# A change to a kernel

A Trainium2 kernel in raw Bass. Each change is traced through the code before it is run; then its result is given, and at the end why.

## The inputs

From the reference program:

~~~python
kernel_name = 'mk_sandwich_d2_jaxref_r8_7ec8b8'
~~~

The reference program's inputs, by name, type and shape:

~~~text
L0_attn_x: float32 [16, 256, 128]
L0_attn_in_proj_w: float32 [128, 512]
L0_attn_conv_w: float32 [256, 4]
L0_attn_conv_b: float32 [256]
L0_attn_x_proj_w: float32 [256, 40]
L0_attn_dt_proj_w: float32 [8, 256]
L0_attn_dt_proj_b: float32 [256]
L0_attn_A_log: float32 [256, 16]
L0_attn_D_param: float32 [256]
L0_attn_out_proj_w: float32 [256, 128]
L0_ffn_wq: float32 [128, 128]
L0_ffn_bq: float32 [128]
L0_ffn_wk: float32 [128, 128]
L0_ffn_bk: float32 [128]
L0_ffn_wv: float32 [128, 128]
L0_ffn_bv: float32 [128]
L0_ffn_wo: float32 [128, 128]
L0_ffn_bo: float32 [128]
L0_ffn_ln1_g: float32 [128]
L0_ffn_ln1_b: float32 [128]
L0_ffn_ln2_g: float32 [128]
L0_ffn_ln2_b: float32 [128]
L0_ffn_wr: float32 [128, 8]
L0_ffn_w1: float32 [8, 128, 512]
L0_ffn_b1: float32 [8, 512]
L0_ffn_w2: float32 [8, 512, 128]
L0_ffn_b2: float32 [8, 128]
L1_attn_W_qkv: float32 [128, 384]
L1_attn_b_qkv: float32 [384]
L1_attn_W_out: float32 [128, 128]
L1_attn_b_out: float32 [128]
L1_ffn_wqkv: float32 [2, 128, 1536]
L1_ffn_q_scale: float32 [2, 64]
L1_ffn_k_scale: float32 [2, 64]
L1_ffn_wo: float32 [2, 512, 128]
L1_ffn_ln_g: float32 [2, 128]
L1_ffn_ln_b: float32 [2, 128]
L1_ffn_w1: float32 [2, 128, 682]
L1_ffn_b1: float32 [2, 682]
L1_ffn_w2: float32 [2, 341, 128]
L1_ffn_b2: float32 [2, 128]
~~~

## The kernel

This version passes the check below. Parts that the changes do not touch are left out, as marked.

~~~python
from contextlib import ExitStack
import numpy as np
import concourse.bass as bass
from concourse import mybir
F32 = mybir.dt.float32
BF16 = mybir.dt.bfloat16
I32, U32 = mybir.dt.int32, mybir.dt.uint32
ALU = mybir.AluOpType
ACT = mybir.ActivationFunctionType
AX = mybir.AxisListType
P = 128
NB, T, C = 16, 256, 128
# ... lines 13 to 15 left out
NE, CAP, PIVOT = 8, NTOK // 4, NTOK
LIST, NPAIR, FILL = 2 * NTOK, 2 * NTOK, 8
NFILL = 2 * CAP // (P * FILL)
def at_least(eng, sem, value):
    if not isinstance(value, int) or value > 0:
        eng.wait_ge(sem, value)
class Steps:
    def __init__(self, eng, sem, per=0):
        self.eng, self.sem, self.per, self.n, self.base = eng, sem, per, 0, 0
# ... lines 25 to 38 left out
    def sb(self, name, shape, dt=F32):
        return self.ctx.enter_context(self.nc.sbuf_tensor(f"{self.tag}_{name}", shape, dt))
    def ps(self, name, shape=(P, 512), dt=F32):
        return self.ctx.enter_context(self.nc.psum_tensor(f"{self.tag}_ps_{name}", list(shape), dt))
    def sem(self, name):
        self.sems.append(self.signals.enter_context(self.nc.semaphore(f"{self.tag}_{name}")))
        return self.sems[-1]
# ... lines 46 to 52 left out
    for sem in sems:
# ... lines 54 to 120 left out
def rotary_tables():
# ... lines 122 to 129 left out
    sign = np.where(np.arange(64) < 32, -1.0, 1.0).astype(f)
    cos, sin = np.cos(freqs.astype(f)), np.sin(freqs.astype(f)) * sign
# ... lines 132 to 142 stand in the diff
    for n in range(2):
        qs, ks = a["L1_ffn_q_scale"][n], a["L1_ffn_k_scale"][n]
        row = np.stack([v for s in (qs, ks) for v in (s, np.concatenate([s[32:], s[:32]]))])
# ... lines 146 to 163 left out
def phase_mamba(nc, w, after, signals, x_dram, x1_dram, slot_dram, y_dram, rows_dram):
    NG, GT, NCH, SQ = 8, 512, 4, 2
    NS, H, KC = 16, 2, 4
    AHEAD, NP, RING = 2, NS // 2, 4
    xv = x_dram.rearrange("(g c p) n -> g p c n", c=NCH, p=P)
    ov = x1_dram.rearrange("(g c p) n -> g p c n", c=NCH, p=P)
    with ExitStack() as ctx:
        m = Arena(nc, ctx, "m", signals)
        ident = m.sb("ident", [P, P])
# ... lines 173 to 389 left out
                def project(g, p):
                    pe.wait_ge(u_sb, 2 * g + 2)
                    for h in range(H):
                        last = pe.matmul(pr[0:104, :], xp_w[:, h, :], u[p][:, h, :], start=(h == 0), stop=(h == 1))
                    last.then_inc(bc_mm, 1)
# ... lines 395 to 754 left out
        self.ident = tile("ident", [P, P], "ident")
# ... lines 756 to 766 left out
        self.off, self.wqkv, self.bqk = flat[:, 0:128], flat[:, 128:512], flat[:, 512:768]
# ... lines 768 to 773 left out
        for dst, src in self.sources:
            sp.dma_start(dst[:], src).then_inc(self.arrived, 16)
    def load_windows(self, sp):
        for dst, src in self.win_sources:
# ... lines 778 to 789 left out
        for dst, src in self.sources:
            sp.dma_start(dst[:], src).then_inc(self.arrived, 16)
def phase_attention(nc, t, experts, old, signals, w, xa_dram, qk_dram, slot_dram):
    NH, HD, G, J, HP = 16, 8, 4, 4, 32
    NCH = T // P
# ... lines 795 to 798 left out
        ident, wq, wk, bq, bk, wv, wo, bv, bo, wr = t.ident, t.wq, t.wk, t.bq, t.bk, t.wv, t.wo, t.bv, t.bo, t.wr
# ... lines 800 to 808 left out
        hT = m.sb("hT", [P, T])
        qk = [m.sb(f"qk{i}", [P, 2, T]) for i in range(2)]
        heads = [m.sb(f"heads{i}", [P, G, 2, T]) for i in range(2)]
        qT, kT = ([x[:, :, i, :] for x in heads] for i in range(2))
# ... lines 813 to 828 left out
        mask, before, place = (m.sb(n, [P, NCH, 2, NE]) for n in ("mask", "before", "place"))
# ... lines 830 to 832 left out
        o_ps = m.ps("o_ps", (P, G, T))
# ... lines 834 to 841 left out
        hn_rd, hT_mm, hT_sb = m.sem("hn_rd"), m.sem("hT_mm"), m.sem("hT_sb")
        qk_mm, qk_sb, v_mm, v_sb = (m.sem(n) for n in ("qk_mm", "qk_sb", "v_mm", "v_sb"))
# ... lines 844 to 846 left out
        s2_mm, exp_rd, pv_mm, oT_sb = m.sem("s2_mm"), m.sem("exp_rd"), m.sem("pv_mm"), m.sem("oT_sb")
# ... lines 848 to 850 left out
        top_s, mask_rd, count_mm, place_s, dest_rd = (m.sem(n) for n in ("top_s", "mask_rd", "count_mm", "place_s", "dest_rd"))
# ... lines 852 to 981 left out
                def maxima(b, g):
                    pe.wait_ge(max_rd, 8 * b + 2 * g + 2)
                    for c in range(NCH):
                        last = pe.transpose(flat[MBANK[g]][:, c * P:(c + 1) * P], mpad[:, c, g, :], ident[:, :])
                    last.then_inc(m_mm, 1)
# ... lines 987 to 1010 left out
                def project(b):
                    pe.wait_ge(o2_sb, b + 1)
                    for c in range(NCH):
                        last = pe.matmul(flat[1][:, c * P:(c + 1) * P], oT2[:, c * P:(c + 1) * P], wo[:, :],
                                         start=True, stop=True)
                    last.then_inc(wo_mm, 1)
# ... lines 1017 to 1134 left out
                def exps(b, t):
                    act.wait_ge(s2_mm, 8 * b + t + 1)
                    at_least(act, pv_mm, 8 * b + t - 1)
                    nc.scalar.activation(pt[t % 2][:, :, :], s2[:, :, :], ACT.Exp).then_inc(exp_rd, 1)
# ... lines 1139 to 1260 left out
                def residual(b, p, stored):
                    dve.wait_ge(wo_mm, b + 1)
                    at_least(dve, xa_out[p], stored)
                    src = flat[1][:, 0:T].rearrange("p (c n) -> p c n", c=NCH)
                    out.mark(dve.tensor_tensor(ob[:, :, :], src, bo[:, :].unsqueeze(1).to_broadcast([P, NCH, C]), ALU.add))
                    out.settle()
                    dve.tensor_tensor(xa[p][:, :, :], ob[:, :, :], xn[:, bass.ds(b * NCH, NCH), :], ALU.add).then_inc(xa_rd, 1)
# ... lines 1268 to 1411 left out
def phase_experts(nc, t, weights, old, signals, x1_dram, xa_dram, slot_dram, y_dram, x2_dram):
    FD, NF = 512, 4
    NG, GT, NCH = 8, 512, 4
    NC = NTOK // P
    ys_out, x2_out = t.ys_out, t.x2_out
    NT, NBUF = NE * CAP // GT, len(ys_out)
# ... lines 1418 to 1421 left out
    with ExitStack() as ctx:
# ... lines 1423 to 1425 left out
        ident, expert_id, pivot, ln_g, ln_b = t.ident, t.expert_id, t.pivot, t.g2, t.b2
# ... lines 1427 to 1443 left out
        ve, rstd, shift = ([m.sb(f"{n}{i}", [P, NCH]) for i in range(2)] for n in ("ve", "rstd", "shift"))
# ... lines 1445 to 1455 left out
        with nc.Block() as block:
            @block.sync
            def _(sp):
# ... lines 1459 to 1481 left out
                TAIL = WTOK - P
# ... lines 1483 to 1521 left out
                def output(n, f):
                    pe.wait_ge(relu_rd, NF * n + f + 1)
                    if f == 0:
                        at_least(pe, yT_sb, n - 1)
                    last = pe.matmul(y_ps[n % 2][:, :], w2[:, n // 2, f, :], hr[n % 2][:, f, :],
                                     start=(f == 0), stop=(f == NF - 1))
                    if f == NF - 1:
                        last.then_inc(y_mm, 1)
# ... lines 1530 to 1571 left out
                def weigh(g):
                    act.wait_ge(yy_in[g], 32)
                    for c in range(NCH):
                        ins = nc.scalar.mul(yy[:, g, 0, c, :], yy[:, g, 0, c, :], gate[:, g * NCH + c, 0:1])
                    ins.then_inc(weighed, 1)
# ... lines 1577 to 1681 left out
                def residual(g):
                    dve.wait_ge(rn_rd, g + 1)
                    dve.tensor_tensor(yy[:, g, 1, :, :], yy[:, g, 1, :, :], x1[:, g * NCH:(g + 1) * NCH, :],
                                      ALU.add).then_inc(x2_rd, 1)
# ... lines 1686 to 1695 left out
WIN, HOP, NWIN = 32, 16, 8
WTOK = HOP * (NWIN - 1) + WIN
def phase_windows(nc, resident, old, signals, x2_dram, x3_dram, r_dram, t):
    NT, TAIL, HD = 18, WTOK - P, 8
    NG, SQ, NCH = NB // 2, 2, 4
    xv, ov, rv = (d.rearrange("(g p c) n -> g p c n", c=NCH, p=P) for d in (x2_dram, x3_dram, r_dram))
    with ExitStack() as ctx:
        m = Arena(nc, ctx, "w", signals)
        ident, off, wqkv, bqk, bv = resident.ident, resident.off, resident.wqkv, resident.bqk, resident.win_bv
# ... lines 1705 to 1715 left out
        nb, rs = (m.sb(n, [P, 4 * SQ * 2]) for n in ("nb", "rs"))
        ri = m.sb("ri", [P, SQ, 4, 2])
        sc, at, aT = (m.sb(n, [P, 4 * SQ * 2, WIN]) for n in ("sc", "at", "aT"))
# ... lines 1719 to 1727 left out
        s_ps = [s_all[:, i, :] for i in range(4)]
        t_ps = [m.ps(f"t{i}") for i in range(2)]
        o_ps, y_ps = m.ps("o"), m.ps("y")
# ... lines 1731 to 1733 left out
        v_mm, v_sb, qk_mm, qk_sb = (m.sem(n) for n in ("v_mm", "v_sb", "qk_mm", "qk_sb"))
        s_mm, sc_rd, nb_rd, sub_rd, ex_rd, aT_rd, pv_mm = (
            m.sem(n) for n in ("s_mm", "sc_rd", "nb_rd", "sub_rd", "ex_rd", "aT_rd", "pv_mm"))
# ... lines 1737 to 1744 left out
        with nc.Block() as block:
# ... lines 1746 to 1841 left out
                def project(g):
                    pe.wait_ge(oT_rd, g + 1)
                    at_least(pe, y_rd, g)
                    if g == 0:
                        pe.wait_ge(wx_in, 16)
                    for h in range(4):
                        last = pe.matmul(y_ps[:, :], oT[g % 2][:, h, :, :].rearrange("p k d -> p (k d)"), wx[:, h, :], start=(h == 0), stop=(h == 3))
                    last.then_inc(y_mm, 1)
# ... lines 1850 to 1905 left out
                def exps(g):
                    act.wait_ge(sub_rd, g + 1)
                    at_least(act, aT_rd, g)
                    nc.scalar.activation(at[:, :, :], sc[:, :, :], ACT.Exp).then_inc(ex_rd, 1)
# ... lines 1910 to 1924 left out
            def _(dve):
# ... lines 1926 to 1968 left out
                def divide(g):
# ... lines 1970 to 2016 left out
class AttentionSignals:
    def __init__(self, m, n):
        self.rT_mm, self.hT_sb, self.v_mm, self.v_sb = (m.sem(f"{s}{n}") for s in ("rT_mm", "hT_sb", "v_mm", "v_sb"))
        self.qs_rd, self.rink_rd, self.kn_rd, self.top_s = (m.sem(f"{s}{n}") for s in ("qs_rd", "rink_rd", "kn_rd", "top_s"))
        self.x_mm, self.rot_rd, self.sum_rd, self.sq_rd = (
            [m.sem(f"{s}{n}{x}") for x in "qk"] for s in ("x_mm", "rot_rd", "sum_rd", "sq_rd"))
        self.ss_rd, self.sc_rd, self.xT_mm, self.xT_sb = (
            [m.sem(f"{s}{n}{x}") for x in "qk"] for s in ("ss_rd", "sc_rd", "xT_mm", "xT_sb"))
        self.s_mm, self.nb_rd, self.ex_rd, self.ri_s = (m.sem(f"{s}{n}") for s in ("s_mm", "nb_rd", "ex_rd", "ri_s"))
        self.pn_rd, self.pT_mm, self.pT_sb, self.pv_mm = (m.sem(f"{s}{n}") for s in ("pn_rd", "pT_mm", "pT_sb", "pv_mm"))
        self.oT_sb, self.wo_mm, self.res_rd = (m.sem(f"{s}{n}") for s in ("oT_sb", "wo_mm", "res_rd"))
# ... lines 2028 to 2033 left out
class LocalWeights:
    def __init__(self, nc, ctx, w):
        m = Arena(nc, ctx, "t")
        self.x_out = [nc.alloc_semaphore(f"t_x_out{i}") for i in range(2)]
# ... lines 2038 to 2044 stand in the diff
# ... lines 2045 to 2057 left out
    def load(self, sp):
        for dst, src in self.sources:
            sp.dma_start(dst[:], src).then_inc(self.arrived, 16)
    def fetch(self, sp, g, r_dram, x3_dram):
        at_least(sp, self.r_in[g % 2], 16 * (g // 2))
        for sem, dst, src in ((self.r_in[g % 2], self.r, r_dram), (self.x3_in, self.x3, x3_dram)):
            rows_ = src[4 * g * P:4 * (g + 1) * P, :].rearrange("(b c p) n -> p b c n", c=2, p=P)
            sp.dma_start(dst[:, 2 * g:2 * g + 2, :, :], rows_).then_inc(sem, 16)
# ... lines 2066 to 2072 stand in the diff
    def group(x, g):
        return x[:, 2 * g:2 * g + 2, :, :].rearrange("p b c n -> p (b c) n")
# ... lines 2075 to 2081 stand in the diff
        sc = [m.sb(f"sc{i}", [P, NH]) for i in range(2)]
        qs = [m.sb(f"qs{i}", [P, NCH, NH]) for i in range(2)]
# ... lines 2084 to 2095 stand in the diff
        ve, rstd = m.sb("ve", [P, FC]), m.sb("rstd", [P, FC])
# ... lines 2097 to 2105 left out
        qk_ps = m.ps("qk", (P, 2, 512))
        a_ps, o_ps = m.ps("a"), m.ps("o")
        s_ps = [m.ps(f"s{i}") for i in range(2)]
        t_ps = [m.ps(f"t{i}") for i in range(2)]
# ... lines 2110 to 2112 left out
        at = [AttentionSignals(m, n) for n in range(2)]
        ff = [FeedForwardSignals(m, n) for n in range(2)]
        end_s, var2_rd, rstd2_rd = m.sem("end_s"), m.sem("var2_rd"), m.sem("rstd2_rd")
# ... lines 2116 to 2125 stand in the diff
            def _(sp):
# ... lines 2127 to 2129 left out
                def gather(n, g):
                    p, x = g % 2, group(R, g)
                    sp.wait_ge(at[n].res_rd, 4 * (g + 1))
                    if g >= 2:
                        sp.wait_ge(ff[n].hn_rd, g - 1)
# ... lines 2135 to 2151 stand in the diff
                    store(g)
                for p in range(2):
                    sp.wait_ge(out_s[p], 16 * NG // 2)
            @block.gpsimd
# ... lines 2156 to 2166 stand in the diff
                    at_least(pool, l.qs_rd, n)
# ... lines 2168 to 2174 stand in the diff
                    pool.wait_ge(l.ss_rd[K], n + 1)
                    at_least(pool, l.rink_rd, n)
                    nc.gpsimd.tensor_scalar(sc[K][:, :], ss[K][:, :], 1e-24, None, ALU.max).then_inc(l.sc_rd[K], 1)
                    pool.wait_ge(l.sc_rd[K], n + 1)
                    at_least(pool, l.kn_rd, n)
                    nc.gpsimd.tensor_tensor(rink[:, :], sc[K][:, :], mhalf[:, :], ALU.pow).then_inc(l.rink_rd, 1)
# ... lines 2181 to 2204 left out
            def _(pe):
                def transpose_r(n, b):
                    if n == 0:
                        pe.wait_ge(t.r_in[b // 2 % 2], 16 * (b // 4 + 1))
                    else:
                        pe.wait_ge(ff[0].ro_rd, b // 2 + 1)
                    for c in range(NCH):
                        last = pe.transpose(a_ps[:, c * P:(c + 1) * P], R[:, b, c, :], ident[:, :])
                    last.then_inc(at[n].rT_mm, 1)
                def project(n, b, c, x):
                    l, i = at[n], NCH * b + c
# ... lines 2216 to 2225 stand in the diff
                    pe.wait_ge(l.sum_rd[Q], i + 1)
                    pe.wait_ge(l.sq_rd[Q], i + 1)
# ... lines 2228 to 2230 left out
                    last.then_inc(l.xT_mm[Q], 1)
                def turn_k(n, b, c):
                    l = at[n]
                    pe.wait_ge(l.kn_rd, NCH * b + c + 1)
                    for j in range(NP):
                        last = pe.transpose(qk_ps[:, K, j * P:(j + 1) * P],
# ... lines 2237 to 2280 stand in the diff
                    pe.wait_ge(l.oT_sb, NCH * b + c + 1)
                    for j in range(NP):
                        last = pe.matmul(a_ps[:, 0:C], oT[c][:, j, :], t.wo[n][:, j, :], start=(j == 0), stop=(j == NP - 1))
# ... lines 2284 to 2336 stand in the diff
                    at_least(pe, f.fT_sb, g)
# ... lines 2338 to 2356 left out
                def feed(n, g):
                    for k in range(2 * NF):
# ... lines 2359 to 2362 left out
                        if k == 3:
# ... lines 2364 to 2367 left out
                            elif n == 0:
                                turn_k(1, 0, 0)
                            if n == 0 and g == NG - 2:
# ... lines 2371 to 2377 stand in the diff
                project_v(0, 0, 0)
                turn_q(0, 0, 0)
                turn_k(0, 0, 0)
                for n in range(2):
                    pe.wait_ge(at[n].v_sb, 1)
# ... lines 2383 to 2387 left out
                    pe.wait_ge(at[n].v_sb, 2)
                    transpose_r(n, 1)
                    turn_q(n, 0, 1)
                    attend(n, 0, first=True)
                    for b in range(1, NB - 2):
# ... lines 2393 to 2400 stand in the diff
                    weigh(n, NB - 1, U - 1)
                    pe.wait_ge(at[n].res_rd, NCH * (NB - 1) + 1)
# ... lines 2403 to 2413 left out
            def _(act):
# ... lines 2415 to 2424 stand in the diff
                    at_least(act, l.ss_rd[x], i)
                    nc.scalar.activation(sq[x][:, :, :].rearrange("p h d -> p (h d)"), qk_ps[:, x, :],
                                         ACT.Square).then_inc(l.sq_rd[x], 1)
# ... lines 2428 to 2434 stand in the diff
                    if c == 0:
                        at_least(act, l.s_mm, U * (b - 1))
                    nc.scalar.copy(qT[b % 2][:, :, c * P:(c + 1) * P],
                                   qk_ps[:, Q, :].rearrange("p (j t) -> p j t", j=NP)).then_inc(l.xT_sb[Q], 1)
                def k_copy(n, b, c):
                    l = at[n]
                    act.wait_ge(l.xT_mm[K], NCH * b + c + 1)
                    if c == 0:
                        at_least(act, l.s_mm, U * (b - 1))
                    for h in range(2):
                        rows_ = slice(h * HD, (h + 1) * HD)
# ... lines 2446 to 2501 stand in the diff
                    at_least(act, f.h_mm, 2 * NF * (g - 1))
# ... lines 2503 to 2514 left out
                for n in range(2):
                    q_copy(n, 0, 0)
                    if n == 0:
                        act.wait_ge(cleared, CLEARED)
# ... lines 2519 to 2524 left out
                    attend(n, 0, first=True)
                    for b in range(1, NB - 2):
# ... lines 2527 to 2533 stand in the diff
# ... lines 2534 to 2548 left out
            def _(dve):
                dve.memset(mhalf[:, :], -0.5)
                def scale_tables(n):
                    for c in range(NCH):
                        ins = dve.tensor_tensor(t.tab[n][:, c, :, :, :], t.tab[n][:, c, :, :, :], t.scale_row[n][:, :, :, :], ALU.mult)
# ... lines 2554 to 2557 left out
                def rotary(n, b, c, x):
# ... lines 2559 to 2561 left out
                    src = qk_ps[:, x, :].rearrange("p (h d) -> p h d", h=NH)
# ... lines 2563 to 2568 left out
                def rotary_sum(n, b, c, x):
                    l, i = at[n], NCH * b + c
                    dve.wait_ge(l.rot_rd[x], i + 1)
                    dve.tensor_tensor(c1[x][:, :, :], c1[x][:, :, :], c2[x][:, :, :], ALU.add).then_inc(l.sum_rd[x], 1)
                def square_sums(n, b, c, x):
                    l, i = at[n], NCH * b + c
                    dve.wait_ge(l.sq_rd[x], i + 1)
                    at_least(dve, l.sc_rd[x], i)
                    dve.tensor_reduce(ss[x][:, :], sq[x][:, :, :], AX.X, ALU.add).then_inc(l.ss_rd[x], 1)
                def scale_k(n, b, c):
                    l, i = at[n], NCH * b + c
                    dve.wait_ge(l.rink_rd, i + 1)
                    dve.wait_ge(l.sum_rd[K], i + 1)
# ... lines 2582 to 2637 stand in the diff
# ... lines 2638 to 2645 left out
                def norm_apply(n, g):
# ... lines 2647 to 2649 left out
                    for c in range(FC):
                        ins = dve.tensor_scalar(hn[:, c, :], h[g % 2][:, c, :], mv[:, c, 0:1], rstd[:, c:c + 1], ALU.subtract, ALU.mult)
# ... lines 2652 to 2659 left out
                def finish(n, g):
# ... lines 2661 to 2679 left out
                    for c in range(FC):
                        ins = dve.tensor_scalar(on[:, c, :], rn[:, c, :], mv2[:, c, 0:1], rstd2[:, c:c + 1], ALU.subtract, ALU.mult)
# ... lines 2682 to 2780 left out
~~~

## The check

Each version is built for the chip and then run in the instruction-level simulator with its race detector on. The run must end, and the outputs must be finite and agree with the reference within bounds. A version can fail by a data race, a semaphore race, a deadlock, NaN or inf, wrong values, a read of memory that it has not written, or a refusal by the build. The simulator fills memory that was never written with NaN and refuses most reads of bytes that still belong to an earlier tile.

## Change 1, to the kernel above

~~~diff
--- before.py
+++ after.py
@@ -132,11 +132,13 @@
     tab = np.stack([np.stack([cos * scale, sin * scale], 1), np.stack([cos / scale, sin / scale], 1)], 1)
     return np.ascontiguousarray(tab.reshape(2, P, 2, 2, 64).transpose(1, 0, 2, 3, 4).astype(f))
 def layout_local(a):
-    i, j = np.arange(P)[:, None], np.arange(192)[None, :]
-    band = np.where((j >= i) & (j <= i + 64), 0.0, -1e30).astype(np.float32)
+    i, j = np.arange(P)[:, None], np.arange(P)[None, :]
+    first = np.where((j >= i - 64) & (j <= i), 0.0, -1e30)
+    later = np.where((j >= i % 64) & (j <= i % 64 + 64), 0.0, -1e30)
+    band = np.stack([np.stack([x] * 4, 1) for x in (first, later)], 1).astype(np.float32)
     out = {
         "identb": np.eye(P, dtype=np.float32).astype(mybir.dt.np(BF16)),
-        "band": np.ascontiguousarray(np.stack([band, band], 1)).astype(mybir.dt.np(BF16)),
+        "band": np.ascontiguousarray(band).astype(mybir.dt.np(BF16)),
         "rotary": rotary_tables(),
     }
     hid = 341
@@ -2038,7 +2040,7 @@
         self.arrived = nc.alloc_semaphore("t_weights")
         self.r_in, self.x3_in = [nc.alloc_semaphore(f"t_r_in{i}") for i in range(2)], nc.alloc_semaphore("t_x3_in")
         self.ident, self.identb = m.sb("ident", [P, P]), m.sb("identb", [P, P], BF16)
-        self.mask = m.sb("mask", [P, 2, 192], BF16)
+        self.mask = m.sb("mask", [P, 2, 4, P], BF16)
         self.wqkv = [m.sb(f"wqkv{n}", [P, 3 * 512]) for n in range(2)]
         self.wo = [m.sb(f"wo{n}", [P, 4, C]) for n in range(2)]
         self.tab = [m.sb(f"tab{n}", [P, 2, 2, 2, 64]) for n in range(2)]
@@ -2066,7 +2068,9 @@
 def phase_local(nc, t, old, r_dram, x3_dram, out_dram):
     NH, HD, NP, NCH = 8, 64, 4, 2
     INNER = NH * HD
-    U, Q, K = NCH * NP, 0, 1
+    HU, Q, K = 4, 0, 1
+    NU = NH // HU
+    U = NCH * NU
     NG, FC, GT, NF, HC = 8, 4, 512, 3, C // 2
     ov = out_dram.rearrange("(g c p) n -> g p c n", c=FC, p=P)
     ident, identb, mask, R = t.ident, t.identb, t.mask, t.r
@@ -2075,7 +2079,7 @@
     with ExitStack() as ctx:
         m = Arena(nc, ctx, "l")
         mhalf = m.sb("mhalf", [P, NH])
-        hT = m.sb("hT", [P, T + 1])
+        hT = [m.sb(f"hT{i}", [P, T + 1]) for i in range(2)]
         sq = [m.sb(f"sq{i}", [P, NH, HD]) for i in range(2)]
         ss = [m.sb(f"ss{i}", [P, NH]) for i in range(2)]
         rink = m.sb("rink", [P, NH])
@@ -2084,12 +2088,13 @@
         c1, c2 = ([m.sb(f"{n}{i}", [P, NH, HD]) for i in range(2)] for n in ("c1", "c2"))
         qT = [m.sb(f"qT{i}", [P, NP, T]) for i in range(2)]
         kT = [m.sb(f"kT{i}", [P, 2, NP, T]) for i in range(2)]
-        v = [m.sb(f"v{i}", [P, NCH, INNER]) for i in range(4)]
-        top, nbias = m.sb("top", [P, 2]), m.sb("nbias", [P, 2, 2])
-        pe_ = [m.sb(f"pe{i}", [P, 2, 192]) for i in range(2)]
-        rs, ri = m.sb("rs", [P, 2, 2]), m.sb("ri", [P, 2])
-        pn = [m.sb(f"pn{i}", [P, 2, 256]) for i in range(2)]
-        pT = [m.sb(f"pT{i}", [P, 4, P]) for i in range(2)]
+        v = [m.sb(f"v{i}", [P, NCH, INNER]) for i in range(3)]
+        near = [m.sb(f"near{i}", [P, INNER]) for i in range(2)]
+        top, nbias = m.sb("top", [P, HU]), m.sb("nbias", [P, 2, HU])
+        pe_ = [m.sb(f"pe{i}", [P, HU, P]) for i in range(2)]
+        rs, ri = m.sb("rs", [P, 2, HU]), m.sb("ri", [P, HU])
+        pn = [m.sb(f"pn{i}", [P, HU, P]) for i in range(2)]
+        pT = [m.sb(f"pT{i}", [P, HU, P]) for i in range(2)]
         oT = [m.sb(f"oT{i}", [P, NP, P]) for i in range(2)]
         h = [m.sb(f"h{i}", [P, FC, C]) for i in range(2)]
         stat, mv = m.sb("stat", [P, FC, 6]), m.sb("mv", [P, FC, 2])
@@ -2116,10 +2121,10 @@
         out_s = [m.sem(f"out{i}") for i in range(2)]
         moved = [m.sem(f"moved{i}") for i in range(2)]
         MOVES = 3 * 16
-        cleared_h = m.sem("cleared_h")
         m.sems += [t.arrived, t.x3_in] + t.r_in + t.x_out
         cleared = m.sem("cleared")
         CLEARED = 5
+        near_in = m.sem("near_in")
         NW = 16 * len(t.sources)
         with nc.Block() as block:
             @block.sync
@@ -2135,17 +2140,29 @@
                     elif n == 1:
                         sp.wait_ge(ff[0].hn_rd, NG - 1 + g)
                     elif g == 0:
-                        sp.wait_ge(cleared_h, 1)
+                        sp.wait_ge(cleared, 1)
                     sp.dma_start(h[p][:, :, 0:HC], x[:, :, 0:HC]).then_inc(moved[p], 16)
                     sp.dma_start(h[p][1:P, :, HC:], x[0:P - 1, :, HC:]).then_inc(moved[p], 16)
                     sp.dma_start(h[p][0:1, 1::2, HC:], x[P - 1:P, 0::2, HC:]).then_inc(moved[p], 16)
+                def bring_near(n, b):
+                    l, z, k = at[n], b % 3, NB * n + b
+                    sp.wait_ge(l.v_sb, NCH * (b + 1))
+                    at_least(sp, l.pv_mm, U * (b - 1))
+                    if n == 1 and b < 2:
+                        sp.wait_ge(at[0].pv_mm, U * (NB - 1 + b))
+                    at_least(sp, near_in, 32 * k)
+                    sp.dma_start(near[k % 2][0:HD, :], v[z][HD:P, 0, :]).then_inc(near_in, 16)
+                    sp.dma_start(near[k % 2][HD:P, :], v[z][0:HD, 1, :]).then_inc(near_in, 16)
                 def store(g):
                     sp.wait_ge(ff[1].ro_rd, g + 1)
                     sp.dma_start(ov[g], ro[g % 2][:, :, :]).then_inc(out_s[g % 2], 16)
-                for g in range(NG):
-                    gather(0, g)
-                for g in range(3):
-                    gather(1, g)
+                for n in range(2):
+                    for b in range(NB):
+                        bring_near(n, b)
+                        if b in (3, 5):
+                            gather(n, b // 2 - 1)
+                    for g in range(2, NG if n == 0 else 3):
+                        gather(n, g)
                 for g in range(NG):
                     if g + 3 < NG:
                         gather(1, g + 3)
@@ -2156,11 +2173,11 @@
             def _(pool):
                 for i in range(2):
                     last = nc.gpsimd.memset(h[i][0:1, 0::2, HC:], 0.0)
-                last.then_inc(cleared_h, 1)
-                nc.gpsimd.memset(hT[:, 0:1], 0.0).then_inc(cleared, 1)
+                last.then_inc(cleared, 1)
+                for i in range(2):
+                    nc.gpsimd.memset(hT[i][:, 0:1], 0.0).then_inc(cleared, 1)
                 for i in range(2):
                     nc.gpsimd.memset(kT[i][:, :, :, :], 0.0).then_inc(cleared, 1)
-                    nc.gpsimd.memset(pn[i][:, :, 0:HD], 0.0).then_inc(cleared, 1)
                 def query_norms(l, b, c):
                     n = NCH * b + c
                     pool.wait_ge(l.ss_rd[Q], n + 1)
@@ -2168,7 +2185,7 @@
                     nc.gpsimd.tensor_scalar(sc[Q][:, :], ss[Q][:, :], 1e-24, None, ALU.max).then_inc(l.sc_rd[Q], 1)
                     pool.wait_ge(l.sc_rd[Q], n + 1)
                     if c == 0:
-                        at_least(pool, l.ex_rd, 2 * U * (b - 1))
+                        at_least(pool, l.ex_rd, NH * NCH * (b - 1))
                     nc.gpsimd.tensor_tensor(qs[b % 2][:, c, :], sc[Q][:, :], mhalf[:, :], ALU.pow).then_inc(l.qs_rd, 1)
                 def key_norms(l, b, c):
                     n = NCH * b + c
@@ -2216,10 +2233,10 @@
                     if c == 0 and x == (K if b == 0 else Q):
                         pe.wait_ge(l.hT_sb, 2 * (b + 1))
                     at_least(pe, l.xT_sb[x], (x + 1) * i)
-                    pe.matmul(qk_ps[:, x, :], hT[:, c * P:(c + 1) * P], t.wqkv[n][:, x * INNER:(x + 1) * INNER],
+                    pe.matmul(qk_ps[:, x, :], hT[b % 2][:, c * P:(c + 1) * P], t.wqkv[n][:, x * INNER:(x + 1) * INNER],
                               start=True, stop=True).then_inc(l.x_mm[x], 1)
                 def project_v(n, b, c):
-                    pe.matmul(a_ps[:, :], hT[:, c * P:(c + 1) * P], t.wqkv[n][:, 2 * INNER:],
+                    pe.matmul(a_ps[:, :], hT[b % 2][:, c * P:(c + 1) * P], t.wqkv[n][:, 2 * INNER:],
                               start=True, stop=True).then_inc(at[n].v_mm, 1)
                 def turn_q(n, b, c):
                     l, i = at[n], NCH * b + c
@@ -2237,44 +2254,60 @@
                                             c1[K][:, 2 * j:2 * j + 2, :].rearrange("p h d -> p (h d)"), ident[:, :])
                     last.then_inc(l.xT_mm[K], 1)
                 def scores(n, b, u):
-                    l, p, c, j = at[n], b % 2, u // NP, u % NP
+                    l, p, c, d = at[n], b % 2, u // NU, u % NU
                     i = U * b + u
-                    if j == 0:
+                    if d == 0:
                         pe.wait_ge(l.xT_sb[Q], NCH * b + c + 1)
                         pe.wait_ge(l.xT_sb[K], 2 * (NCH * b + c + 1))
-                    at_least(pe, l.ex_rd, 2 * (i - 1))
-                    k0 = 0 if c == 0 else P - HD
-                    nk = P if c == 0 else 192
-                    both = s_ps[u % 2][:, 0:384].rearrange("p (h k) -> p h k", h=2)[:, :, 0:nk]
-                    pe.matmul(both, identb[:, :], mask[:, :, 192 - nk:], start=True, stop=False)
-                    pe.matmul(both, qT[p][:, j, c * P:(c + 1) * P], kT[p][:, :, j, k0:k0 + nk],
-                              start=False, stop=True).then_inc(l.s_mm, 1)
+                    at_least(pe, l.ex_rd, HU * (i - 1))
+                    bank = s_ps[u % 2][:, :].rearrange("p (h k) -> p h k", h=HU)
+                    pe.matmul(bank, identb[:, :], mask[:, c, :, :], start=True, stop=False, skip_group_check=True)
+                    for k in range(2):
+                        j = 2 * d + k
+                        if c == 0:
+                            last = pe.matmul(bank[:, 2 * k:2 * k + 2, :], qT[p][:, j, 0:P], kT[p][:, :, j, 0:P],
+                                             start=False, stop=True, skip_group_check=True)
+                        else:
+                            for r in range(2):
+                                q0 = P + r * HD
+                                last = pe.matmul(bank[r * HD:(r + 1) * HD, 2 * k:2 * k + 2, :], qT[p][:, j, q0:q0 + HD],
+                                                 kT[p][:, :, j, q0 - HD:q0 + HD], start=False, stop=True, skip_group_check=True)
+                    last.then_inc(l.s_mm, 1)
                 def transpose_p(n, b, u):
-                    l, c = at[n], u // NP
+                    l = at[n]
                     i = U * b + u
                     pe.wait_ge(l.pn_rd, i + 1)
                     at_least(pe, l.pT_sb, i - 1)
-                    for h in range(2):
-                        last = pe.transpose(t_ps[u % 2][:, h * P:(h + 1) * P], pn[u % 2][:, h, P:2 * P], ident[:, :])
-                    if c == 1:
-                        for h in range(2):
-                            last = pe.transpose(t_ps[u % 2][:, (2 + h) * P:(3 + h) * P], pn[u % 2][:, h, 0:P], ident[:, :])
+                    for h in range(HU):
+                        last = pe.transpose(t_ps[u % 2][:, h * P:(h + 1) * P], pn[u % 2][:, h, :], ident[:, :])
                     last.then_inc(l.pT_mm, 1)
                 def weigh(n, b, u):
-                    l, z, c, j = at[n], b % 4, u // NP, u % NP
+                    l, z, c, d = at[n], b % 3, u // NU, u % NU
                     pe.wait_ge(l.pT_sb, U * b + u + 1)
-                    if j == 0:
+                    if d == 0:
                         at_least(pe, l.oT_sb, NCH * b + c)
                         if c == 0:
                             pe.wait_ge(l.v_sb, NCH * (b + 1))
                             if b == 0 and n == 1:
                                 pe.wait_ge(ff[0].ob_rd, NG)
-                    for h in range(2):
-                        dst = o_ps[h * HD:(h + 1) * HD, j * P:(j + 1) * P]
-                        cols = slice((2 * j + h) * HD, (2 * j + h + 1) * HD)
-                        last = pe.matmul(dst, v[z][:, c, cols], pT[u % 2][:, h, :], start=True, stop=(c == 0), skip_group_check=True)
-                        if c == 1:
-                            last = pe.matmul(dst, v[z][:, 0, cols], pT[u % 2][:, 2 + h, :], start=False, stop=True, skip_group_check=True)
+                        else:
+                            k = NB * n + b
+                            pe.wait_ge(near_in, 32 * (k + 1))
+                    for k in range(2):
+                        j = 2 * d + k
+                        if c == 0:
+                            for h in range(2):
+                                cols = slice((2 * j + h) * HD, (2 * j + h + 1) * HD)
+                                last = pe.matmul(o_ps[h * HD:(h + 1) * HD, j * P:(j + 1) * P], v[z][:, 0, cols], pT[u % 2][:, 2 * k + h, :],
+                                                 start=True, stop=True, skip_group_check=True)
+                        else:
+                            for r in range(2):
+                                vals = near[(NB * n + b) % 2][:, :] if r == 0 else v[z][:, 1, :]
+                                for h in range(2):
+                                    cols = slice((2 * j + h) * HD, (2 * j + h + 1) * HD)
+                                    dst = o_ps[h * HD:(h + 1) * HD, j * P + r * HD:j * P + (r + 1) * HD]
+                                    last = pe.matmul(dst, vals[:, cols], pT[u % 2][:, 2 * k + h, r * HD:(r + 1) * HD],
+                                                     start=True, stop=True, skip_group_check=True)
                     last.then_inc(l.pv_mm, 1)
                 def output(n, b, c):
                     l = at[n]
@@ -2284,53 +2317,59 @@
                     last.then_inc(l.wo_mm, 1)
                 def attend(n, b, first=False, last=0):
                     l = at[n]
-                    for u in range(U):
-                        scores(n, b, u)
-                        if u == 2:
-                            turn_k(n, b, 1)
-                        if u == 6 and last < 2:
-                            turn_k(n, b + 1, 0)
-                        if u >= 2:
-                            transpose_p(n, b, u - 2)
-                        elif not first:
-                            transpose_p(n, b - 1, u - 2 + U)
-                        if u >= 3:
-                            weigh(n, b, u - 3)
-                        elif not first:
-                            weigh(n, b - 1, u - 3 + U)
-                        if u == 0 and last < 2:
-                            project(n, b + 1, 0, Q)
-                            if not first:
-                                pe.wait_ge(l.res_rd, NCH * (b - 1) + 1)
-                            project_v(n, b + 1, 0)
-                        if u == 2 and last < 2:
-                            turn_q(n, b + 1, 0)
-                            project(n, b + 1, 0, K)
+                    scores(n, b, 0)
+                    if not first:
+                        transpose_p(n, b - 1, U - 1)
+                    if last < 2:
+                        project(n, b + 1, 0, Q)
+                    if not first:
+                        weigh(n, b - 1, U - 2)
+                        if last < 2:
+                            pe.wait_ge(l.v_sb, NCH * (b + 1))
+                        else:
+                            pe.wait_ge(l.res_rd, NCH * (b - 1))
+                        output(n, b - 1, 0)
+                    scores(n, b, 1)
+                    transpose_p(n, b, 0)
+                    turn_k(n, b, 1)
+                    if not first:
+                        weigh(n, b - 1, U - 1)
+                    if last < 2:
+                        turn_q(n, b + 1, 0)
+                        if not first:
+                            pe.wait_ge(l.res_rd, NCH * (b - 1) + 1)
+                        project_v(n, b + 1, 0)
+                        project(n, b + 1, 0, K)
+                    scores(n, b, 2)
+                    transpose_p(n, b, 1)
+                    if last < 2:
+                        project(n, b + 1, 1, Q)
+                    weigh(n, b, 0)
+                    if not first:
+                        if last < 2:
                             pe.wait_ge(l.v_sb, NCH * (b + 1) + 1)
-                            project_v(n, b + 1, 1)
-                        if u == 3 and not first:
-                            if last < 2:
-                                pe.wait_ge(l.v_sb, NCH * (b + 2))
-                            else:
-                                pe.wait_ge(l.res_rd, NCH * (b - 1) + 1)
-                            output(n, b - 1, 1)
-                        if u == 4 and last < 2:
-                            project(n, b + 1, 1, Q)
-                        if u == 5 and last < 1:
-                            if first:
-                                pe.wait_ge(l.v_sb, NCH * (b + 2))
-                            else:
-                                pe.wait_ge(l.res_rd, NCH * b)
-                            transpose_r(n, b + 2)
-                        if u == 6 and last < 2:
-                            turn_q(n, b + 1, 1)
-                            project(n, b + 1, 1, K)
-                        if u == 7:
-                            if last == 0:
-                                pe.wait_ge(l.hT_sb, 2 * (b + 3))
-                            else:
-                                pe.wait_ge(l.res_rd, NCH * b)
-                            output(n, b, 0)
+                        else:
+                            pe.wait_ge(l.res_rd, NCH * (b - 1) + 1)
+                        output(n, b - 1, 1)
+                    if last < 1:
+                        if first:
+                            pe.wait_ge(l.v_sb, NCH * (b + 1) + 1)
+                        else:
+                            pe.wait_ge(l.res_rd, NCH * b)
+                        transpose_r(n, b + 2)
+                    scores(n, b, 3)
+                    transpose_p(n, b, 2)
+                    if last < 2:
+                        turn_k(n, b + 1, 0)
+                    weigh(n, b, 1)
+                    if last < 2:
+                        turn_q(n, b + 1, 1)
+                        if last == 0:
+                            pe.wait_ge(l.hT_sb, 2 * (b + 3))
+                        else:
+                            pe.wait_ge(l.res_rd, NCH * b)
+                        project_v(n, b + 1, 1)
+                        project(n, b + 1, 1, K)
                 def transposes(n, g):
                     f = ff[n]
                     pe.wait_ge(f.hn_rd, g + 1)
@@ -2371,7 +2410,7 @@
                                 project(1, 0, 0, K)
                                 project_v(1, 0, 0)
                 pe.wait_ge(t.arrived, NW)
-                pe.wait_ge(cleared, 1)
+                pe.wait_ge(cleared, 3)
                 transpose_r(0, 0)
                 project(0, 0, 0, K)
                 project(0, 0, 0, Q)
@@ -2393,8 +2432,8 @@
                         attend(n, b)
                     attend(n, NB - 2, last=1)
                     attend(n, NB - 1, last=2)
-                    transpose_p(n, NB - 1, U - 2)
-                    weigh(n, NB - 1, U - 3)
+                    pe.wait_ge(at[n].res_rd, NCH * (NB - 1))
+                    output(n, NB - 1, 0)
                     transpose_p(n, NB - 1, U - 1)
                     weigh(n, NB - 1, U - 2)
                     transposes(n, 0)
@@ -2415,10 +2454,10 @@
                 def shift(n, b):
                     l = at[n]
                     act.wait_ge(l.rT_mm, b + 1)
-                    at_least(act, l.v_mm, NCH * b)
-                    at_least(act, l.x_mm[K], NCH * b)
-                    nc.scalar.copy(hT[0:HD, 0:T], a_ps[0:HD, 0:T]).then_inc(l.hT_sb, 1)
-                    nc.scalar.copy(hT[HD:P, 1:T + 1], a_ps[HD:P, 0:T]).then_inc(l.hT_sb, 1)
+                    at_least(act, l.v_mm, NCH * (b - 1))
+                    at_least(act, l.x_mm[K], NCH * (b - 1))
+                    nc.scalar.copy(hT[b % 2][0:HD, 0:T], a_ps[0:HD, 0:T]).then_inc(l.hT_sb, 1)
+                    nc.scalar.copy(hT[b % 2][HD:P, 1:T + 1], a_ps[HD:P, 0:T]).then_inc(l.hT_sb, 1)
                 def square(n, b, c, x):
                     l, i = at[n], NCH * b + c
                     act.wait_ge(l.rot_rd[x], i + 1)
@@ -2428,7 +2467,7 @@
                 def v_copy(n, b, c):
                     l = at[n]
                     act.wait_ge(l.v_mm, NCH * b + c + 1)
-                    nc.scalar.copy(v[b % 4][:, c, :], a_ps[:, :]).then_inc(l.v_sb, 1)
+                    nc.scalar.copy(v[b % 3][:, c, :], a_ps[:, :]).then_inc(l.v_sb, 1)
                 def q_copy(n, b, c):
                     l = at[n]
                     act.wait_ge(l.xT_mm[Q], NCH * b + c + 1)
@@ -2446,56 +2485,56 @@
                         nc.scalar.copy(kT[b % 2][rows_, h, :, c * P:(c + 1) * P],
                                        qk_ps[rows_, K, :].rearrange("p (j t) -> p j t", j=NP)).then_inc(l.xT_sb[K], 1)
                 def exps(n, b, u):
-                    l, c, j = at[n], u // NP, u % NP
+                    l, c, d = at[n], u // NU, u % NU
                     i = U * b + u
                     act.wait_ge(l.nb_rd, i + 1)
                     at_least(act, l.pn_rd, i - 1)
-                    nk = P if c == 0 else 192
-                    for h in range(2):
-                        head = 2 * j + h
-                        nc.scalar.activation(pe_[u % 2][:, h, 0:nk], s_ps[u % 2][:, h * 192:h * 192 + nk], ACT.Exp,
+                    for h in range(HU):
+                        head = HU * d + h
+                        nc.scalar.activation(pe_[u % 2][:, h, :], s_ps[u % 2][:, h * P:(h + 1) * P], ACT.Exp,
                                              bias=nbias[:, u % 2, h:h + 1], scale=qs[b % 2][:, c, head:head + 1],
                                              accum_out=rs[:, u % 2, h:h + 1]).then_inc(l.ex_rd, 1)
                 def p_copy(n, b, u):
-                    l, c = at[n], u // NP
+                    l = at[n]
                     i = U * b + u
                     act.wait_ge(l.pT_mm, i + 1)
                     at_least(act, l.pv_mm, i - 1)
-                    k = 2 * (c + 1)
-                    nc.scalar.copy(pT[u % 2][:, 0:k, :], t_ps[u % 2][:, 0:k * P].rearrange("p (h t) -> p h t", h=k)).then_inc(l.pT_sb, 1)
+                    nc.scalar.copy(pT[u % 2][:, :, :], t_ps[u % 2][:, :].rearrange("p (h t) -> p h t", h=HU)).then_inc(l.pT_sb, 1)
                 def o_copy(n, b, c):
                     l = at[n]
-                    act.wait_ge(l.pv_mm, U * b + NP * (c + 1))
+                    act.wait_ge(l.pv_mm, U * b + NU * (c + 1))
                     at_least(act, l.wo_mm, NCH * b + c - 1)
                     nc.scalar.copy(oT[c][:, :, :], o_ps[:, :].rearrange("p (j t) -> p j t", j=NP)).then_inc(l.oT_sb, 1)
                 def attend(n, b, first=False, last=0):
-                    for u in range(U):
-                        if u >= 2:
-                            p_copy(n, b, u - 2)
-                        elif not first:
-                            p_copy(n, b - 1, u - 2 + U)
-                        if u % 2 == 1 and last < 2:
-                            square(n, b + 1, u // 4, u // 2 % 2)
-                        exps(n, b, u)
-                        if u == 0 and last < 2:
-                            v_copy(n, b + 1, 0)
-                        if u == 1:
-                            k_copy(n, b, 1)
-                        if u == 2:
-                            if not first:
-                                o_copy(n, b - 1, 1)
-                            if last < 2:
-                                q_copy(n, b + 1, 0)
-                                v_copy(n, b + 1, 1)
-                        if u == 5:
-                            if last < 2:
-                                k_copy(n, b + 1, 0)
-                        if u == 6:
-                            if last < 2:
-                                q_copy(n, b + 1, 1)
-                            o_copy(n, b, 0)
-                            if last < 1:
-                                shift(n, b + 2)
+                    if not first:
+                        p_copy(n, b - 1, U - 1)
+                    exps(n, b, 0)
+                    if last < 2:
+                        square(n, b + 1, 0, Q)
+                    p_copy(n, b, 0)
+                    k_copy(n, b, 1)
+                    exps(n, b, 1)
+                    if not first:
+                        o_copy(n, b - 1, 1)
+                    if last < 2:
+                        q_copy(n, b + 1, 0)
+                        v_copy(n, b + 1, 0)
+                        square(n, b + 1, 0, K)
+                    p_copy(n, b, 1)
+                    exps(n, b, 2)
+                    if last < 2:
+                        square(n, b + 1, 1, Q)
+                    if last < 1:
+                        shift(n, b + 2)
+                    p_copy(n, b, 2)
+                    if last < 2:
+                        k_copy(n, b + 1, 0)
+                    exps(n, b, 3)
+                    o_copy(n, b, 0)
+                    if last < 2:
+                        q_copy(n, b + 1, 1)
+                        v_copy(n, b + 1, 1)
+                        square(n, b + 1, 1, K)
                 def affine(n, g):
                     f = ff[n]
                     act.wait_ge(f.t_mm, g + 1)
@@ -2527,7 +2566,6 @@
                         attend(n, b)
                     attend(n, NB - 2, last=1)
                     attend(n, NB - 1, last=2)
-                    p_copy(n, NB - 1, U - 2)
                     p_copy(n, NB - 1, U - 1)
                     affine(n, 0)
                     o_copy(n, NB - 1, 1)
@@ -2582,56 +2620,69 @@
                     dve.tensor_tensor(c1[K][:, :, :], c1[K][:, :, :], rink[:, :].unsqueeze(2).to_broadcast([P, NH, HD]),
                                       ALU.mult).then_inc(l.kn_rd, 1)
                 def maxima(n, b, u):
-                    l, c, j = at[n], u // NP, u % NP
+                    l, c, d = at[n], u // NU, u % NU
                     i = U * b + u
                     dve.wait_ge(l.s_mm, i + 1)
-                    nk = P if c == 0 else 192
-                    if j == 0:
+                    if d == 0:
                         dve.wait_ge(l.qs_rd, NCH * b + c + 1)
-                    src = s_ps[u % 2][:, 0:384].rearrange("p (h k) -> p h k", h=2)[:, :, 0:nk]
                     at_least(dve, l.nb_rd, i)
-                    dve.tensor_reduce(top[:, :], src, AX.X, ALU.max, negate=True).then_inc(l.top_s, 1)
+                    dve.tensor_reduce(top[:, :], s_ps[u % 2][:, :].rearrange("p (h k) -> p h k", h=HU), AX.X, ALU.max,
+                                      negate=True).then_inc(l.top_s, 1)
                     dve.wait_ge(l.top_s, i + 1)
-                    at_least(dve, l.ex_rd, 2 * (i - 1))
-                    dve.tensor_tensor(nbias[:, u % 2, :], top[:, :], qs[b % 2][:, c, 2 * j:2 * j + 2], ALU.mult).then_inc(l.nb_rd, 1)
+                    at_least(dve, l.ex_rd, HU * (i - 1))
+                    dve.tensor_tensor(nbias[:, u % 2, :], top[:, :], qs[b % 2][:, c, HU * d:HU * (d + 1)], ALU.mult).then_inc(l.nb_rd, 1)
                 def divide(n, b, u):
-                    l, c = at[n], u // NP
+                    l = at[n]
                     i = U * b + u
-                    dve.wait_ge(l.ex_rd, 2 * (i + 1))
-                    nk = P if c == 0 else 192
+                    dve.wait_ge(l.ex_rd, HU * (i + 1))
                     at_least(dve, l.pn_rd, i)
                     dve.reciprocal(ri[:, :], rs[:, u % 2, :]).then_inc(l.ri_s, 1)
                     dve.wait_ge(l.ri_s, i + 1)
                     at_least(dve, l.pT_mm, i - 1)
-                    for h in range(2):
-                        ins = dve.tensor_scalar(pn[u % 2][:, h, 256 - nk:256], pe_[u % 2][:, h, 0:nk], ri[:, h:h + 1], None, ALU.mult)
-                    ins.then_inc(l.pn_rd, 1)
+                    dve.tensor_tensor(pn[u % 2][:, :, :], pe_[u % 2][:, :, :], ri[:, :].unsqueeze(2).to_broadcast([P, HU, P]),
+                                      ALU.mult).then_inc(l.pn_rd, 1)
                 def residual(n, b, c):
                     l = at[n]
                     dve.wait_ge(l.wo_mm, NCH * b + c + 1)
                     dve.tensor_tensor(R[:, b, c, :], a_ps[:, 0:C], R[:, b, c, :], ALU.add).then_inc(l.res_rd, 1)
                 def attend(n, b, first=False, last=0):
-                    for u in range(U):
-                        maxima(n, b, u)
-                        if u > 0:
-                            divide(n, b, u - 1)
-                        elif not first:
-                            divide(n, b - 1, U - 1)
-                        if u in (0, 4) and not first:
-                            residual(n, b - 1, u // 4)
-                        if last < 2:
-                            c, x = u // 4, u // 2 % 2
-                            if u % 2 == 0:
-                                rotary(n, b + 1, c, x)
-                            else:
-                                rotary_sum(n, b + 1, c, x)
-                                square_sums(n, b + 1, c, x)
-                        if u == 0:
-                            scale_k(n, b, 1)
-                        if u == 4 and last < 2:
-                            scale_k(n, b + 1, 0)
-                        if last == 2 and u == 6:
-                            norm_stats(n, 0)
+                    maxima(n, b, 0)
+                    if not first:
+                        square_sums(n, b, 1, K)
+                        divide(n, b - 1, U - 1)
+                    if last < 2:
+                        rotary(n, b + 1, 0, Q)
+                        rotary_sum(n, b + 1, 0, Q)
+                    if not first:
+                        residual(n, b - 1, 0)
+                    scale_k(n, b, 1)
+                    maxima(n, b, 1)
+                    if last < 2:
+                        square_sums(n, b + 1, 0, Q)
+                    divide(n, b, 0)
+                    if last < 2:
+                        rotary(n, b + 1, 0, K)
+                        rotary_sum(n, b + 1, 0, K)
+                    maxima(n, b, 2)
+                    if last < 2:
+                        square_sums(n, b + 1, 0, K)
+                    divide(n, b, 1)
+                    if last < 2:
+                        rotary(n, b + 1, 1, Q)
+                        rotary_sum(n, b + 1, 1, Q)
+                    if not first:
+                        residual(n, b - 1, 1)
+                    if last < 2:
+                        scale_k(n, b + 1, 0)
+                    else:
+                        norm_stats(n, 0)
+                    maxima(n, b, 3)
+                    if last < 2:
+                        square_sums(n, b + 1, 1, Q)
+                    divide(n, b, 2)
+                    if last < 2:
+                        rotary(n, b + 1, 1, K)
+                        rotary_sum(n, b + 1, 1, K)
                 def norm_stats(n, g):
                     f, ln = ff[n], lns[n]
                     ln.turn(g)
~~~

### Trace

1. Hunks in order.
- `layout_local`: `band` becomes [P, 2, 4, P], with `first` and `later` masks; `mask` takes that shape.
- Constants: HU=4, NU=2, U=4.
- Buffers: `hT` doubled; `v` has 3 slots; new `near[2]` [P, 512]; `top`, `nbias`, `rs`, `ri`, `pe_`, `pn`, `pT` are four heads wide.
- Semaphores: `cleared_h` removed, `near_in` added, CLEARED stays 5.
- SP: `gather` waits on `cleared`; new `bring_near`; new issue order.
- Pool: memsets change; the `ex_rd` threshold is rewritten.
- PE: `project`, `project_v`, `scores`, `transpose_p`, `weigh`, `attend`, `cleared` 3, new tail.
- ACT: `shift`, `v_copy`, `exps`, `p_copy`, `o_copy`, `attend`, tail.
- DVE: `maxima`, `divide`, `attend`.

2. `cleared`. Increments: `h` memsets 1, two `hT` 2, two `kT` 2, total 5, equal to CLEARED. PE's wait for 3 follows the `hT` memsets and SP's wait for 1 follows `h`. All increments come from one queue, Pool. The `pn` memset is gone, and `divide` now writes all of `pn[u % 2]`, so nothing unwritten is read there.

3. Mask values. For c=0, query i may see keys i-64..i of columns 0:128. For c=1, r=0, keys are 64..191 and query 128+i sees j from i to i+64, so keys 64+i..128+i. For r=1, keys are 128..255 and `i % 64` gives the same window. `near` rows 0:64 hold `v[z][HD:P, 0]` (tokens 64..127) and rows 64:128 hold `v[z][0:HD, 1]` (tokens 128..191), matching r=0.

4. PSUM bits. The mask matmul writes 4×128 = 512 fp32, one bank, with `start=True`; the score matmuls add onto set bits. In `weigh`, every matmul has `start=True, stop=True` on its own columns. The Trainium skill, "PSUM — Partial Sum Buffer", says such a start clears bits and leaves data, so earlier columns survive.

5. `near_in` counts. Each `bring_near` adds 32. Call k waits `at_least(sp, near_in, 32 * k)` before issuing, so only one pair is in flight. Can PE's wait `32 * (k + 1)` be met by pair k+1? Pair k+1 is issued only once the count is already 32(k+1), so the value is first reached by pair k alone. For k=0, 1, 31 the thresholds are 32, 64, 1024. The SP wait closes this.

6. Reuse of `near[k % 2]`. The last reader of call k-2 is `weigh(b-2, 3)`, which brings `pv_mm` to 4(b-1), the value waited for. For n=1: b=0 waits `at[0].pv_mm` 60, covering `weigh(0, 14, 3)`; b=1 waits 64, covering batch 15.

7. Reuse of `v[b % 3]`. `v_copy(b+1, 0)` overwrites the slot of b-2. It waits on `v_mm` of `project_v(b+1, 0)`, issued in `attend(b)`, after `weigh(b-2, 3)` in `attend(b-1)`. `weigh(b-2, 2)` waited on `near_in` for the DMA that read that slot. Matmuls complete in program order according to the Trainium skill, "TensorE: Matmul & The Clock Gate", so the chain holds.

8. Users of `a_ps` in `attend(b)`, middle trip b=5: `output(4,0)` waits `v_sb` 12 (copy of `project_v(5,1)`); `project_v(6,0)` waits `res_rd` 9; `output(4,1)` waits `v_sb` 13; `transpose_r(7)` waits `res_rd` 10; `project_v(6,1)` waits `hT_sb` 16. Each names the previous reader. For first=True, `transpose_r(2)` waits `v_sb` 3; `project_v(1,0)` follows `project(1,0,Q)`, which waits `hT_sb` 4. For b=15, the outputs wait `res_rd` 28 and 29 behind `v_sb` 30... `project_v(15,1)` from `attend(14)` is the previous writer of `a_ps`, read by `v_copy(15,1)`, which raises `v_sb` to 32.

9. That last case needs its own trace. In `attend(15, last=2)`, `output(14,0)` waits only `res_rd` 28 and `oT_sb` 29; `res_rd` 28 was already waited for in `attend(14)`. What orders it after `v_copy(15,1)`? ACT's `attend(14)` ends `o_copy(14,0)`, `q_copy(15,1)`, `v_copy(15,1)`, `square(15,1,K)`. PE's waits before the output: `scores(15,0)` waits `xT_sb[Q]` 31 and `xT_sb[K]` 62 (`k_copy(15,0)`, earlier), and `ex_rd` 4·59; `transpose_p(14,3)` waits `pn_rd` 60 and `pT_sb` 58; `weigh(14,2)` waits `pT_sb` 59, `oT_sb` 29 and, for n=0, `near_in` 480. No ACT increment among these comes after `v_copy(15,1)`. But `pn_rd` 60 is `divide(14,3)`, which DVE issues in `attend(15)` after `square_sums(15,1,K)`. That waits `sq_rd[K]` 32, raised by `square(15,1,K)`, which ACT issues after `v_copy(15,1)`. ACT is strict FIFO, so the chain through DVE orders the PSUM read before the output's write. The suspicion closes, by a transitive path only.

10. Moved `square_sums(b,1,K)`. It now runs in `attend(b)` only `if not first`. For b=0, `scale_k(0,1)` waits `rink_rd` 2, which needs `ss_rd[K]` 2, which needs `square_sums(0,1,K)` in the DVE prologue. The old loop also issued none for b=0 inside `attend(0)` while running `scale_k(0,1)` at u=0, so the prologue had to supply it. Counts per batch stay two per side.

11. Deadlock on SP. `gather(n,0)` after `bring_near(3)` needs `res_rd` 4, from `residual(1,1)` in `attend(2)`, which needs only `near` of batch 1. `gather(n,1)` after b=5 needs `res_rd` 8, from `attend(4)`. For n=1, g=0,1 wait on `ff[0].hn_rd` 7 and 8, from layer 0. `bring_near(1,0)` comes after `gather(0,7)`, which waits `hn_rd` 6, reachable without it. DVE's `norm_stats(n,0)` in `attend(15)` needs only `gather(n,0)`. No cycle forms.

12. Engine interleave, b=5. ACT `exps(5,0)` needs `nb_rd` 21 and `pn_rd` 19, both earlier. `p_copy(4,3)` precedes it and needs `divide(4,3)`, whose inputs come from `attend(4)`. `p_copy(5,0)` needs `transpose_p(5,0)`, behind `output(4,0)` (`oT_sb` 9, from `attend(4)`) and `divide(5,0)`; DVE reaches that after `residual(4,0)`, `scale_k(5,1)`, `maxima(5,1)`, `square_sums(6,0,Q)`, all fed by earlier PE, ACT and Pool work. `shift(7)` precedes `p_copy(5,2)` and needs `transpose_r(7)`, needing `residual(4,1)`, needing `output(4,1)` and `o_copy(4,1)`; each is earlier on its engine. `o_copy(5,0)` waits `pv_mm` 22, `weigh(5,1)`, behind `turn_k(6,0)` and `scale_k(6,0)`, which are reachable.

13. Other reuse. `hT[b % 2]`: `shift(b)` waits counts 2(b-1) and `rT_mm` b+1, which together cover batch b-2. `qs`: 16 exps per batch, threshold 16(b-1). `o_ps`: `weigh` d=0 waits `oT_sb` 2b+c. `kT`/`qT`: `s_mm` 4(b-1). Tail: `output(15,0)` waits `res_rd` 30 and `oT_sb` 31; `weigh(15,2)`, `p_copy(15,3)` line up. The remaining tail lines are left out.

14. Space per partition: `hT` +1028, `v` −4096, `near` +4096, `pe_` +1024, `mask` +1280 bytes; `pn` and `pT` are unchanged. The total cannot be formed; growth is about 3.4 KiB. `divide` takes two SBUF inputs from partition 0, which is legal.

15. Weighing. No fault is certain on the printed lines. The riskiest accesses are the write of `a_ps` by `output(14,0)`, closed by `dve.wait_ge(l.sq_rd[x], i + 1)` ahead of `divide`, and the `near` DMAs, closed by `at_least(sp, near_in, 32 * k)`. The omitted prologues and tails hold the remaining risk. The version should pass.

Verdict before the run: it passes the check (chance of passing: 62 in 100).

### Result

The version passed the check. It also gave the right result on a Trainium2 chip.

## Why change 1 passed

A near version deadlocked:

~~~text
DeadlockException: Deadlock detected!
simulate(): machine quiescent with 38 timeline(s) still parked — deadlock:
  Core 0: DVE waits for PE, PE waits for SP, SP waits for DVE.
  Core 0: DVE is stuck at I-23180 (TensorTensor, kernel.py:2650): l_wo_mm0 (Sem200) is 16 and must be >= 17. PE I-16189 (Matmult, kernel.py:2319) would add 1, but comes 12 instructions after I-16176, where PE is stuck; 15 more instructions 
~~~

From that version to this one:

~~~diff
--- before.py
+++ after.py
@@ -2160,11 +2160,8 @@
                     for b in range(NB):
                         bring_near(n, b)
-                        if b % 2 == 1 and b > 2:
-                            if n == 0:
-                                gather(0, b // 2 - 1)
-                            elif b // 2 - 1 < 3:
-                                gather(1, b // 2 - 1)
-                    if n == 0:
-                        gather(0, NG - 1)
+                        if b in (3, 5):
+                            gather(n, b // 2 - 1)
+                    for g in range(2, NG if n == 0 else 3):
+                        gather(n, g)
                 for g in range(NG):
                     if g + 3 < NG:
~~~

The weakest place is the issue order on SP, where `bring_near` and `gather` share one stream and each wait blocks all that follows. PE's `weigh` waits on `near_in`, so no SP wait ahead of `bring_near(n, b)` may need PE work behind that `weigh`. The rule comes from the code; the message prints the cycle.

`if b in (3, 5)` interleaves only groups 0 and 1. For n=0 they wait on `res_rd` 4 and 8 and, for g=0, `cleared`. Groups from 2 on also wait `sp.wait_ge(ff[n].hn_rd, g - 1)`, raised by the DVE norm stage; `norm_stats(n, 0)` first runs in the last `attend`. `for g in range(2, NG if n == 0 else 3)` puts those groups after all 16 `bring_near` calls.

The near version's `b % 2 == 1 and b > 2` issued `gather(0, 2)` after `bring_near(0, 7)`. SP parks on `hn_rd` 1, so `bring_near(0, 8)` never issues. PE's next unmet wait is `near_in` 288 in `weigh(8, 2)` of `attend(9)`, likely I-16176. `output(8, 0)` behind it would add the 17th `wo_mm`, which `residual(8, 0)` waits for: `l_wo_mm0` "is 16 and must be >= 17". That closes DVE, PE, SP, DVE.

The trace in hindsight. The forecast was right. Step 11 decided it: it checked the waits of the interleaved groups 0 and 1 and found no cycle, without naming the `hn_rd` wait for g ≥ 2 as the reason later groups cannot be interleaved as in the near version.

Step 8's fragment "behind `v_sb` 30" names a real but earlier wait: PE waits `v_sb` 30 and then 31 in `attend(14)`, and neither covers `v_copy(15,1)`, which raises 32 and is ordered by step 9's chain. Step 14's "about 3.4 KiB" is high: its items sum to 3332 bytes, 3380 with `top`, `nbias`, `rs` and `ri`, about 3.3 KiB.

Step 10 inferred the left-out DVE prologue; step 13 left the tails open; step 14 formed no total. The pass and the chip run settle these.

To carry over. When a new DMA that a compute engine waits on is interleaved with existing waits in one issuing engine's stream, check every wait placed ahead of it, including branches taken only on later trips (`if g >= 2`), for whether it needs work that lies behind that DMA.
